# A change to a kernel

A Trainium2 kernel in Tile for eight cores. Each change is traced through the code before it is run; then its result is given, and at the end why.

## The inputs

From the reference program:

~~~python
kernel_name = 'mk_prb_d2_jaxref_r4_730af6'
~~~

The reference program's inputs, by name, type and shape, before any split over the cores:

~~~text
L0_attn_x: bfloat16 [1, 4096, 256]
L0_attn_W_q: bfloat16 [256, 256]
L0_attn_W_k: bfloat16 [256, 256]
L0_attn_W_v: bfloat16 [256, 256]
L0_attn_W_g: bfloat16 [256, 256]
L0_attn_W_o: bfloat16 [256, 256]
L0_attn_log_decay: bfloat16 [256]
L0_ffn_expert_sel: bfloat16 [16, 256]
L0_ffn_keys: bfloat16 [16, 256, 128]
L0_ffn_values: bfloat16 [16, 128, 256]
L1_attn_Wg: bfloat16 [4, 256, 256]
L1_attn_bg: bfloat16 [4, 256]
L1_attn_Wv: bfloat16 [4, 256, 256]
L1_attn_bv: bfloat16 [4, 256]
L1_attn_Wd: bfloat16 [4, 256, 256]
L1_attn_bd: bfloat16 [4, 256]
L1_attn_gate_W: bfloat16 [256, 4]
L1_ffn_gate_w: bfloat16 [8, 256]
L1_ffn_gate_b: bfloat16 [8]
L1_ffn_expert_bias: bfloat16 [8]
L1_ffn_w1: bfloat16 [8, 256, 1024]
L1_ffn_b1: bfloat16 [8, 1024]
L1_ffn_w2: bfloat16 [8, 1024, 256]
L1_ffn_b2: bfloat16 [8, 256]
~~~

## The kernel

This version passes the check below.

~~~python
from contextlib import ExitStack
import concourse.bass as bass
import concourse.tile as tile
from concourse import mybir
from concourse.libnrt import PhysicalAddress
from concourse.replica_groups import get_dma_mask_from_physical, logical_to_physical_core_id
BF = mybir.dt.bfloat16
F32 = mybir.dt.float32
F16 = mybir.dt.float16
I32 = mybir.dt.int32
A = mybir.AluOpType
ACT = mybir.ActivationFunctionType
AX = mybir.AxisListType
NT = 4
NB = 15
NS = NB * 64
PAIRS = [range(b, min(b + 2, NB)) for b in range(0, NB, 2)]
class Pinned:
    on = False
    def __init__(self, tc, engine):
        self.tc, self.engine = tc, engine
    def __getattr__(self, name):
        call = getattr(self.engine, name)
        def pinned(*args, **kw):
            ins = call(*args, **kw)
            return self.tc.keep_in_program_order(ins) if self.on else ins
        return pinned
GROUPS = [list(range(8))]
def input_shard_spec():
    return {"L0_attn_x": (None, ("core_a", "core_b", "hbm"), None)}
def kernel(tc, ins, outs):
    nc = tc.nc
    ins = {k: v[:] for k, v in ins.items()}
    out = outs[0]
    Pinned.on = False
    PE, DVE, AC = (Pinned(tc, e) for e in (nc.tensor, nc.vector, nc.scalar))
    x_in = ins["L0_attn_x"]
    pid = nc.vector.partition_id()
    with ExitStack() as st:
        cp = st.enter_context(tc.sbuf_pool(name="const", bufs=1))
        wp = st.enter_context(tc.sbuf_pool(name="work", bufs=1))
        sp = st.enter_context(tc.sbuf_pool(name="stream", bufs=3))
        zp = st.enter_context(tc.sbuf_pool(name="zs", bufs=5))
        dp = st.enter_context(tc.tile_pool(name="dram", bufs=1, space=bass.MemoryType.DRAM))
        pm = st.enter_context(tc.psum_pool(name="pm", bufs=4))
        pa = st.enter_context(tc.psum_pool(name="pa", bufs=1))
        ps = st.enter_context(tc.psum_pool(name="ps", bufs=2))
        def sb(shape, dt, name, pool=wp, tag=None):
            return pool.tile(shape, dt, name=name, tag=tag or name)
        def mm(o, l, r, start, stop):
            return PE.matmul(o, l, r, start=start, stop=stop, skip_group_check=True)
        def after(later, earlier, kind=mybir.DependencyClass.NoSync):
            tc.add_manual_dep(later.ins, earlier.ins.name, mybir.DependencyInfo(kind, mybir.DependencyReason.DATA), reason="queue order")
        x = sb([128, NT, 256], BF, "x")
        xr = x_in[0].rearrange("(j p) d -> p j d", p=128)
        nc.sync.dma_start(out=x[:, 0:2], in_=xr[:, 0:2])
        nc.scalar.dma_start(out=x[:, 2:4], in_=xr[:, 2:4])
        W5 = sb([128, 5, 2, 256], BF, "W5", cp)
        w5 = {}
        for i, n in enumerate(("q", "k", "g", "v", "o")):
            src = ins["L0_attn_W_" + n]
            w5[n] = W5[:, i]
            nc.sync.dma_start(out=w5[n], in_=src.rearrange("(o p) d -> p o d", p=128) if n == "o" else src.rearrange("(p o) d -> p o d", o=2))
        sm24 = sb([24, 256], BF, "sm24", cp)
        nc.scalar.dma_start(out=sm24[0:16, :], in_=ins["L0_ffn_expert_sel"])
        nc.scalar.dma_start(out=sm24[16:24, :], in_=ins["L1_ffn_gate_w"])
        ld = sb([128, 1], BF, "ld", cp)
        nc.scalar.dma_start(out=ld[:], in_=ins["L0_attn_log_decay"][0:1].partition_broadcast(128))
        keys = sb([128, 16, 2, 128], BF, "keys", tag="T4a")
        for q in range(2):
            nc.sync.dma_start(out=keys[:, q * 8:(q + 1) * 8], in_=ins["L0_ffn_keys"][q * 8:(q + 1) * 8].rearrange("e (p k) h -> p e k h", k=2))
        vals = sb([128, 16, 256], BF, "vals", tag="T4b")
        def load_vals(q):
            return nc.sync.dma_start(out=vals[:, q * 8:(q + 1) * 8], in_=ins["L0_ffn_values"][q * 8:(q + 1) * 8].rearrange("e h v -> h e v"))
        load_vals(0)
        ones = sb([128, 128], BF, "ones", cp)
        nc.vector.memset(ones[:], 1.0)
        mhalf = sb([128, NT], F32, "mhalf", cp)
        nc.vector.memset(mhalf[:], -0.5)
        warm = sb([128, 1], F32, "warm", cp)
        nc.scalar.activation(out=warm[:], in_=mhalf[:, 0:1], func=ACT.Sigmoid)
        pw = ps.tile([128, 4, 128], F32, name="pt")
        for i in range(8):
            mm(pw[:], ones[:], ones[:].unsqueeze(1).broadcast_to([128, 4, 128]), start=True, stop=True)
        ident = sb([128, 128], BF, "ident", cp)
        nc.gpsimd.affine_select(out=ident[:], in_=ones[:], pattern=[[1, 128]], compare_op=A.is_equal, fill=0.0, base=0, channel_multiplier=-1)
        class LN:
            def __init__(self, src, name):
                self.src = src
                self.last = None
                self.xn = sb([128, NT, 256], BF, name + "xn")
                self.xT = sb([128, 2, 512], BF, name + "xT")
                self.mv = sb([128, NT, 2], F32, name + "mv")
                self.rs = sb([128, NT], F32, name + "rs")
            def stats(self, js):
                for j in js:
                    st6 = sp.tile([128, 6], F32, name="st6")
                    bn = nc.vector.bn_stats(out=st6[:], in_=self.src[:, j])
                    if j == js[0] and self.last is not None:
                        after(bn, self.last)
                    nc.vector.bn_aggr(out=self.mv[:, j], in_=st6[:])
                s = slice(js[0], js[-1] + 1)
                self.last = nc.vector.tensor_scalar(out=self.rs[:, s], in0=self.mv[:, s, 1], scalar1=1e-5, scalar2=None, op0=A.add)
                nc.gpsimd.tensor_tensor(out=self.rs[:, s], in0=self.rs[:, s], in1=mhalf[:, s], op=A.pow)
            def norm(self, js):
                for j in js:
                    nc.vector.tensor_scalar(out=self.xn[:, j], in0=self.src[:, j], scalar1=self.mv[:, j, 0:1], scalar2=self.rs[:, j:j + 1], op0=A.subtract, op1=A.mult)
            def turn(self, js, copy):
                n = len(js)
                ptt = ps.tile([128, 2, n, 128], BF, name="pt")
                for i, j in enumerate(js):
                    for k in range(2):
                        PE.transpose(ptt[:, k, i], self.xn[:, j, k::2], ident[:])
                return copy(out=self.xT[:, :, js[0] * 128:(js[-1] + 1) * 128], in_=ptt[:].rearrange("p k j t -> p k (j t)"))
        smT = sb([128, 2, 136], BF, "smT", cp)
        pt = ps.tile([128, 2, 136], F32, name="pt")
        for k in range(2):
            mm(pt[:, k, 0:128], sm24[:, k::2], ident[0:24, 0:16].unsqueeze(1).broadcast_to([24, 8, 16]), start=(k == 0), stop=False)
            mm(pt[:, k, 128:136], sm24[:, k::2], ident[0:24, 16:24], start=False, stop=(k == 1))
        nc.scalar.copy(out=smT[:], in_=pt[:])
        Msb = sb([128, 2, 256], BF, "Msb", cp)
        pM = pm.tile([128, 2, 256], F32, name="mm")
        for d1 in range(2):
            for o in range(2):
                mm(pM[:, d1], w5["q"][:, o, d1::2], w5["k"][:, o], start=(d1 == 0 and o == 0), stop=(d1 == 1 and o == 1))
        nc.scalar.copy(out=Msb[:], in_=pM[:])
        ln1 = LN(x, "a")
        for js in ((0, 1), (2, 3)):
            ln1.stats(js)
        for js, copy in (((0, 1), nc.scalar.copy), ((2, 3), nc.vector.tensor_copy)):
            ln1.norm(js)
            last_x = ln1.turn(js, copy)
        xT = ln1.xT
        wT = {}
        for n in ("v", "g", "o"):
            t = sb([128, 2, 256], BF, "wT_" + n, cp)
            pt = pa.tile([128, 2, 256], BF, name="pt_" + n, tag="acc1" if n == "g" else "acc0")
            for o in range(2):
                for k in range(2):
                    nc.tensor.transpose(pt[:, k, o * 128:(o + 1) * 128], w5[n][:, o, k::2], ident[:])
            (nc.scalar.copy if n == "g" else nc.vector.tensor_copy)(out=t[:], in_=pt[:])
            wT[n] = t
        m01 = sb([128, 128], BF, "m01", cp)
        nc.gpsimd.affine_select(out=m01[:], in_=ones[:], pattern=[[1, 128]], compare_op=A.is_ge, fill=0.0, base=0, channel_multiplier=-1)
        nc.gpsimd.affine_select(out=m01[:], in_=m01[:], pattern=[[-32, 4], [0, 32]], compare_op=A.is_ge, fill=0.0, base=0, channel_multiplier=1)
        dec = sb([128, 1], F32, "dec", cp)
        nc.scalar.activation(out=dec[:], in_=ld[:], func=ACT.Sigmoid)
        dmask = sb([128, 128], F32, "dmask", cp)
        dstep = sb([128, 128], F32, "dstep", cp)
        ds_ = nc.vector.tensor_scalar(out=dstep[:], in0=m01[:], scalar1=dec[:], scalar2=None, op0=A.mult)
        after(ds_, last_x)
        nc.vector.tensor_tensor_scan(out=dmask[:], data0=dstep[:], data1=ident[:], initial=0.0, op0=A.mult, op1=A.add)
        U = sb([128, 128], BF, "U", cp)
        nc.gpsimd.affine_select(out=U[:], in_=ones[:], pattern=[[1, 128]], compare_op=A.is_ge, fill=0.0, base=-1, channel_multiplier=-1)
        def iota(shape, dt, name, pattern, base, cm):
            t = sb(shape, dt, name, cp)
            nc.gpsimd.iota(t[:], pattern=pattern, base=base, channel_multiplier=cm, allow_small_or_imprecise_dtypes=True)
            return t
        iot = iota([128, NS], F16, "iot", [[1, NS]], 0, 0)
        k64 = iota([128, 7], F32, "k64", [[64, 7]], 64, 0)
        e64 = iota([128, 8], F32, "e64", [[64, 8]], 0, 0)
        eb = iota([128, 8], F32, "eb", [[-64, 8]], 448, 0)
        sidx = iota([128, 8], F32, "sidx", [[128, 8]], 0, 1)
        bidx = iota([128, 8], F32, "bidx", [[1, 8]], 0, 0)
        rsel = sb([128, 8, 9], BF, "rsel", cp)
        nc.gpsimd.affine_select(out=rsel[:], in_=ones[:, 0:72].rearrange("p (r i) -> p r i", i=9), pattern=[[1, 8], [-1, 9]], compare_op=A.is_equal, fill=0.0, base=0, channel_multiplier=0)
        rev = iota([128, 8], F32, "rev", [[-1, 8]], 8, 0)
        id16 = sb([128, 128], F16, "id16", cp)
        nc.gpsimd.tensor_copy(out=id16[:], in_=ident[:])
        f8 = sb([64, 8], F32, "f8", cp)
        f8_ = nc.vector.tensor_reduce(out=f8[:], in_=ident[0:64, 0:64].rearrange("p (e f) -> p f e", e=8), axis=AX.X, op=A.add)
        e8 = sb([64, 8], F32, "e8", cp)
        e8_ = nc.vector.tensor_reduce(out=e8[:], in_=ident[0:64, 0:64].rearrange("p (e f) -> p e f", e=8), axis=AX.X, op=A.add)
        nc.vector.tensor_tensor(out=e8[:], in0=e8[:], in1=bidx[0:64], op=A.mult)
        after(f8_, ds_)
        after(e8_, f8_)
        mysel = sb([128, 9], BF, "mysel", cp)
        my_ = nc.vector.tensor_copy(out=mysel[:], in_=rsel[:].rearrange("p r i -> p (r i)")[:, bass.ds(pid * 9, 9)])
        after(my_, e8_)
        pdv = sb([64, 1], F32, "pdv", cp)
        nc.vector.tensor_reduce(out=pdv[:], in_=e8[:], axis=AX.X, op=A.add)
        b24 = sb([24, 128], BF, "b24", cp)
        for i, n in enumerate(("bg", "bv", "bd")):
            nc.gpsimd.dma_start(out=b24[i * 8:(i + 1) * 8, :], in_=ins["L1_attn_" + n].rearrange("m (h p) -> (m h) p", p=128))
        b1n = sb([128, 128], BF, "b1n", cp)
        nc.gpsimd.memset(b1n[64:128], 0.0)
        nc.gpsimd.dma_start(out=b1n[0:64], in_=ins["L1_ffn_b1"].rearrange("e (f p) -> (e f) p", p=128))
        y = sb([128, 8, 256], BF, "y")
        nc.gpsimd.memset(y[64:128, 7], 0.0)
        nc.gpsimd.dma_start(out=y[64:72, 7], in_=ins["L1_ffn_b2"])
        gW = sb([128, 2, 4], BF, "gW", cp)
        nc.gpsimd.dma_start(out=gW[:], in_=ins["L1_attn_gate_W"].rearrange("(p k) m -> p k m", k=2))
        gb = sb([128, 2, 8], BF, "gb", cp)
        nc.gpsimd.dma_start(out=gb[:, 0], in_=ins["L1_ffn_gate_b"].partition_broadcast(128))
        nc.gpsimd.dma_start(out=gb[:, 1], in_=ins["L1_ffn_expert_bias"].partition_broadcast(128))
        gbs = sb([128, 12], F32, "gbs", cp)
        nc.gpsimd.memset(gbs[:, 8:12], 0.0)
        nc.gpsimd.tensor_tensor(out=gbs[:, 0:8], in0=gb[:, 0], in1=gb[:, 1], op=A.add)
        bT = sb([128, 88], F32, "bT", cp)
        r1 = sb([128, NT, 256], F32, "r1")
        for j in range(NT):
            nc.gpsimd.tensor_scalar(out=r1[:, j], in0=x[:, j], scalar1=ln1.mv[:, j, 0:1], scalar2=ln1.rs[:, j:j + 1], op0=A.subtract, op1=A.mult)
            nc.gpsimd.tensor_tensor(out=r1[:, j], in0=r1[:, j], in1=x[:, j], op=A.add)
        selT = sb([128, 512], BF, "selT")
        p = pm.tile([128, 512], F32, name="mm")
        for k in range(2):
            mm(p[:], smT[:, k, 0:128], xT[:, k], start=(k == 0), stop=(k == 1))
        nc.scalar.activation(out=selT[:], in_=p[:], func=ACT.Sigmoid)
        wa = {}
        for n in ("Wg", "Wv", "Wd"):
            wa[n] = sb([128, 4, 2, 256], BF, "a" + n, cp)
        def load_wa(m2, names=("Wg", "Wv", "Wd")):
            return [nc.sync.dma_start(out=wa[n][:, m2 * 2:m2 * 2 + 2], in_=ins["L1_attn_" + n][m2 * 2:m2 * 2 + 2].rearrange("m (p k) e -> p m k e", k=2)) for n in names]
        selb = [sb([128, 8, 512], BF, f"selb{i}", tag=("T10", "S0")[i]) for i in range(2)]
        last_val = load_vals(1)
        def spread(es):
            return [nc.vector.stream_shuffle(out=selb[e // 8][:, e % 8].bitcast(F32), in_=selT[:].bitcast(F32), mask=[e] * 32) for e in es]
        spread(range(6))
        def after_sel(d):
            after(d, last_val)
        for d in load_wa(0) + load_wa(1):
            after_sel(d)
        w1 = sb([128, 8, 2, 1024], BF, "w1", cp)
        w2 = sb([128, 8, 8, 256], BF, "w2", cp)
        for e in range(0, 8, 2):
            after_sel(nc.sync.dma_start(out=w1[:, e:e + 2], in_=ins["L1_ffn_w1"][e:e + 2].rearrange("e (p k) f -> p e k f", k=2)))
            after_sel(nc.sync.dma_start(out=w2[:, e:e + 2], in_=ins["L1_ffn_w2"][e:e + 2].rearrange("e (f p) d -> p e f d", p=128)))
        YT = sb([128, 2, 512], BF, "YT")
        gate = sb([128, 2, 512], BF, "gate")
        for o in range(2):
            p = pm.tile([128, 512], F32, name="mm")
            for k in range(2):
                mm(p[:], Msb[:, k, o::2], xT[:, k], start=(k == 0), stop=(k == 1))
            nc.scalar.copy(out=YT[:, o], in_=p[:])
        V = sb([128, NT, 256], BF, "V")
        for j2 in range(2):
            p = pm.tile([128, 2, 256], F32, name="mm")
            for j in range(2):
                for k in range(2):
                    jj = j2 * 2 + j
                    mm(p[:, j], xT[:, k, jj * 128:(jj + 1) * 128], wT["v"][:, k], start=(j == 0 and k == 0), stop=(j == 1 and k == 1))
            nc.scalar.copy(out=V[:, j2 * 2:j2 * 2 + 2], in_=p[:])
        for o in range(2):
            p = pm.tile([128, 512], F32, name="mm")
            for k in range(2):
                mm(p[:], wT["g"][:, k, o * 128:(o + 1) * 128], xT[:, k], start=(k == 0), stop=(k == 1))
            nc.scalar.activation(out=gate[:, o], in_=p[:], func=ACT.Sigmoid)
        ST = sb([128, NT, 128], BF, "ST")
        p = pm.tile([128, NT, 128], F32, name="mm")
        for j in range(NT):
            for k in range(2):
                mm(p[:, j], xT[:, k, j * 128:(j + 1) * 128], YT[:, k, j * 128:(j + 1) * 128], start=(j == 0 and k == 0), stop=(j == NT - 1 and k == 1))
        st_ = nc.vector.tensor_tensor(out=ST[:], in0=p[:], in1=dmask[:].unsqueeze(1).broadcast_to([128, NT, 128]), op=A.mult)
        for d in spread(range(6, 8)):
            after(d, st_)
        acc = [pa.tile([128, 2, 256], F32, name=f"acc{i}") for i in range(2)]
        scT = sb([128, 16, 512], BF, "scT", tag="T2")
        x1 = sb([128, NT, 256], F32, "x1")
        ln2 = LN(x1, "b")
        xT2 = ln2.xT
        def scores(hf, groups=range(8)):
            ts = slice(hf * 256, hf * 256 + 256)
            for e2 in groups:
                p = pm.tile([128, 2, 256], F32, name="mm")
                for i in range(2):
                    for k in range(2):
                        mm(p[:, i], keys[:, e2 * 2 + i, k], xT[:, k, ts], start=(i == 0 and k == 0), stop=(i == 1 and k == 1))
                o = scT[:, e2 * 2:e2 * 2 + 2, ts]
                sl = selb[e2 // 4][:, e2 % 4 * 2:e2 % 4 * 2 + 2, ts]
                if e2 % 2 or hf == 0:
                    nc.scalar.activation(out=o, in_=p[:], func=ACT.Relu)
                    nc.vector.tensor_tensor(out=o, in0=o, in1=sl, op=A.mult)
                else:
                    nc.vector.scalar_tensor_tensor(out=o, in0=p[:], scalar=0.0, in1=sl, op0=A.max, op1=A.mult)
        def val(j):
            o_ = acc[j % 2][:, j // 2]
            for o in range(2):
                mm(o_, gO[:, o, j * 128:(j + 1) * 128], wT["o"][:, o], start=(j < 2 and o == 0), stop=False)
            for e in range(16):
                mm(o_, scT[:, e, j * 128:(j + 1) * 128], vals[:, e], start=False, stop=(e == 15))
        def resid(j):
            nc.vector.tensor_tensor(out=x1[:, j], in0=acc[j % 2][:, j // 2], in1=r1[:, j], op=A.add)
        def ln2_of(j):
            resid(j)
            ln2.stats((j,))
            ln2.norm((j,))
        scores(0, range(2))
        gO = sb([128, 2, 512], BF, "gO")
        for o in range(2):
            p = pm.tile([128, NT, 128], F32, name="mm")
            for j in range(NT):
                mm(p[:, j], V[:, j, o * 128:(o + 1) * 128], ST[:, j], start=(j == 0), stop=(j == NT - 1))
            gO_ = nc.vector.tensor_tensor(out=gO[:, o], in0=p[:].rearrange("p j t -> p (j t)"), in1=gate[:, o], op=A.mult)
        scores(0, range(2, 4))
        for d in spread(range(8, 10)):
            after(d, gO_)
        scores(0, range(4, 5))
        for d in spread(range(10, 12)):
            after(d, gO_)
        for d in spread(range(12, 16)):
            after(d, gO_)
        scores(0, range(5, 8))
        PE.on = True
        def turn(j):
            ln2.turn((j,), nc.scalar.copy)
        scores(1, range(2))
        val(0)
        ln2_of(0)
        val(1)
        ln2_of(1)
        scores(1, range(2, 8))
        turn(0)
        val(2)
        ln2_of(2)
        turn(1)
        pt = ps.tile([128, 88], BF, name="pt")
        PE.transpose(pt[:, 0:24], b24[:], ident[0:24, 0:24])
        PE.transpose(pt[:, 24:88], b1n[0:64], ident[0:64, 0:64])
        nc.scalar.copy(out=bT[:], in_=pt[:])
        val(3)
        ln2_of(3)
        turn(2)
        xn2 = ln2.xn
        hA = sb([128, 2, 8, 512], BF, "hA", tag="T2")
        hs, Ac = hA[:, 0], hA[:, 1]
        snd = sb([128, 2, 8], F32, "snd")
        rcv = sb([128, 8, 16], F32, "rcv")
        SRC = (("Wg", ACT.Sigmoid), ("Wv", ACT.Tanh), ("Wd", ACT.Sigmoid))
        Z = [None] * 8
        def gate_v(c, lo, hi):
            zg, zv, _, xs = (t[:, lo:hi] for t in Z[c])
            (nc.gpsimd if c < 4 else DVE).tensor_tensor(out=xs, in0=zg, in1=zv, op=A.mult)
        def proj(c, lo, hi, between=()):
            m, h = c // 2, c % 2
            if Z[c] is None:
                Z[c] = [zp.tile([128, 512], F32 if n == "Wd" else BF, name="z" + n, bufs=5 if n == "Wd" else 4) for n, _ in SRC] + [zp.tile([128, 512], BF, name="xs")]
            n_ = hi - lo
            fit = 512 // n_
            banks = [pm.tile([128, 512], F32, name="mm") for _ in range(0, 3, fit)]
            pz = [banks[i // fit][:, i % fit * n_:(i % fit + 1) * n_] for i in range(3)]
            for i, (n, f) in enumerate(SRC):
                first, last = i % fit == 0, i % fit == fit - 1 or i == 2
                for k in range(2):
                    mm(pz[i], wa[n][:, m, k, h * 128:(h + 1) * 128], xT2[:, k, lo:hi], start=(k == 0 and first), stop=(k == 1 and last))
                for work in between[i:i + 1]:
                    work()
            for i, (n, f) in enumerate(SRC):
                AC.activation(out=Z[c][i][:, lo:hi], in_=pz[i], func=f, bias=bT[:, i * 8 + c:i * 8 + c + 1])
            if c < 4:
                gate_v(c, lo, hi)
            a = Z[c][2][:, lo:hi]
            if c < 4:
                nc.gpsimd.tensor_scalar(out=a, in0=a, scalar1=0.998, scalar2=0.001, op0=A.mult, op1=A.add)
            else:
                AC.activation(out=a, in_=a, func=ACT.Copy, scale=0.998, bias=0.001)
        def scan_h(c, lo=0, hi=512):
            return DVE.tensor_tensor_scan(out=hs[:, c, lo:hi], data0=Z[c][2][:, lo:hi], data1=Z[c][3][:, lo:hi], initial=hs[:, c, lo - 1:lo] if lo else 0.0, op0=A.mult, op1=A.add)
        def scan_a(c):
            DVE.tensor_tensor_scan(out=Ac[:, c], data0=Z[c][2][:], data1=Z[c][2][:], initial=1.0, op0=A.mult, op1=A.bypass)
        def scan(c):
            scan_h(c)
            scan_a(c)
        def tails(c):
            return (nc.gpsimd if c < 6 else DVE).tensor_copy(out=snd[:, :, c], in_=hA[:, :, c, 511])
        def weigh(c):
            e = nc.gpsimd if c < 7 else DVE
            for i in range(2):
                e.tensor_tensor(out=hA[:, i, c], in0=hA[:, i, c], in1=combb[:, c // 2], op=A.mult)
        def add_up(c):
            nc.gpsimd.tensor_tensor(out=hs[:, c], in0=hs[:, c], in1=hs[:, c - 2], op=A.add)
        lg = sb([128, NT, 12], F32, "lg")
        def logits():
            p = pa.tile([128, NT, 12], F32, name="plg", tag="acc0")
            for j in range(NT):
                for k in range(2):
                    mm(p[:, j, 0:8], xT2[:, k, j * 128:(j + 1) * 128], smT[:, k, 128:136], start=(j == 0 and k == 0), stop=False)
                    mm(p[:, j, 8:12], xT2[:, k, j * 128:(j + 1) * 128], gW[:, k], start=False, stop=(j == NT - 1 and k == 1))
            nc.vector.tensor_tensor(out=lg[:], in0=p[:], in1=gbs[:].unsqueeze(1).broadcast_to([128, NT, 12]), op=A.add)
        proj(0, 0, 256)
        proj(1, 0, 384)
        proj(2, 0, 384, (lambda: ln2.turn((3,), nc.vector.tensor_copy), logits))
        proj(0, 256, 512)
        proj(1, 384, 512)
        def top1(v, n, name):
            mx = sb([128, NT], F32, name + "mx")
            c = sb([128, NT, n], F32, name + "c")
            m2 = sb([128, NT], F32, name + "m2")
            hot = sb([128, NT, n], BF if n == 8 else F32, name + "h")
            def b(t):
                return t[:].unsqueeze(2).broadcast_to([128, NT, n])
            nc.vector.tensor_reduce(out=mx[:], in_=v, axis=AX.X, op=A.max)
            nc.vector.tensor_tensor(out=c[:], in0=v, in1=b(mx), op=A.is_equal)
            nc.vector.tensor_tensor(out=c[:], in0=c[:], in1=rev[:, 8 - n:8].unsqueeze(1).broadcast_to([128, NT, n]), op=A.mult)
            nc.vector.tensor_reduce(out=m2[:], in_=c[:], axis=AX.X, op=A.max)
            nc.vector.tensor_tensor(out=hot[:], in0=c[:], in1=b(m2), op=A.is_equal)
            return mx, hot
        _, oh = top1(lg[:, :, 0:8], 8, "oh")
        pr = pa.tile([128, NT + 1, 8], F32, name="prk", tag="acc1")
        seq = []
        for j in range(NT):
            seq += [(j, ones, i) for i in range(j)] + [(j, U, j)]
        seq += [(NT, ones, i) for i in range(NT)]
        for n, (j, l, i) in enumerate(seq):
            mm(pr[:, j], l[:], oh[:, i], start=(n == 0), stop=(n == len(seq) - 1))
        rk = sb([128, NT + 1, 8], F32, "rk")
        nc.vector.tensor_copy(out=rk[:], in_=pr[:])
        ge = sb([128, 8, 7], F32, "ge")
        nc.vector.tensor_tensor(out=ge[:], in0=rk[:, NT].unsqueeze(2).broadcast_to([128, 8, 7]), in1=k64[:].unsqueeze(1).broadcast_to([128, 8, 7]), op=A.is_gt)
        ob = sb([128, 8], F32, "ob")
        nc.vector.tensor_reduce(out=ob[:], in_=ge[:], axis=AX.X, op=A.add)
        c0 = sb([128, 8], F32, "c0")
        nc.vector.scalar_tensor_tensor(out=c0[:], in0=ob[:], scalar=-64.0, in1=eb[:], op0=A.mult, op1=A.add)
        oi = sb([128, 8], F32, "oi")
        nc.vector.tensor_tensor_scan(out=oi[:], data0=ob[:], data1=ob[:], initial=0.0, op0=A.add, op1=A.bypass)
        ovr = sb([128, NT, 8], F32, "ovr")
        nc.vector.scalar_tensor_tensor(out=ovr[:], in0=rk[:, 0:NT], scalar=64.0, in1=oh[:], op0=A.is_ge, op1=A.mult)
        rke = sb([128, NT, 8], F32, "rke")
        nc.gpsimd.tensor_tensor(out=rke[:], in0=rk[:, 0:NT], in1=e64[:].unsqueeze(1).broadcast_to([128, NT, 8]), op=A.add)
        nc.gpsimd.tensor_tensor(out=rke[:], in0=rke[:], in1=oh[:], op=A.mult)
        le = sb([64, 7, 8], F32, "le")
        nc.vector.tensor_tensor(out=le[:], in0=oi[0:64].unsqueeze(1).broadcast_to([64, 7, 8]), in1=bidx[0:64, 0:7].unsqueeze(2).broadcast_to([64, 7, 8]), op=A.is_le)
        ef = sb([64, 7], F32, "ef")
        ef_ = nc.vector.tensor_reduce(out=ef[:], in_=le[:], axis=AX.X, op=A.add)
        eidx = sb([1, 7], I32, "eidx")
        nc.vector.tensor_scalar(out=eidx[:], in0=ef[0:1], scalar1=7.0, scalar2=None, op0=A.min)
        cst = sb([128, 8], F32, "cst")
        cst_ = nc.vector.scalar_tensor_tensor(out=cst[:], in0=oi[:], scalar=64.0, in1=c0[:], op0=A.mult, op1=A.add)
        def b8(t):
            return t[:].unsqueeze(1).broadcast_to([128, NT, 8])
        po = sb([128, NT, 8], F32, "po")
        po_ = nc.vector.tensor_tensor(out=po[:], in0=ovr[:], in1=b8(cst), op=A.mult)
        base = sb([128, NT], F32, "base")
        base_ = nc.vector.tensor_reduce(out=base[:], in_=rke[:], axis=AX.X, op=A.add)
        after(base_, po_)
        after(ef_, po_)
        pos = sb([128, NT], F32, "pos")
        nc.vector.tensor_reduce(out=pos[:], in_=po[:], axis=AX.X, op=A.add)
        nc.vector.tensor_tensor(out=pos[:], in0=pos[:], in1=base[:], op=A.add)
        cp16 = sb([128, NT, 8], F16, "cp16")
        nc.gpsimd.memset(cp16[:], 0.0)
        nc.gpsimd.tensor_copy(out=cp16[:, :, 4], in_=pos[:])
        P = []
        for j in range(NT):
            t = sb([128, NS], BF, f"P{j}", tag=("YT", "gate", "V", "gO")[j])
            last_P = nc.vector.tensor_scalar(out=t[:], in0=iot[:], scalar1=pos[:, j:j + 1], scalar2=None, op0=A.is_equal)
            P.append(t)
        W = [None] * NB
        ovb = sb([128, 7, 8], F32, "ovb")
        for e in range(8):
            W[e] = (w1[:, e], w2[:, e], bT[:, 24 + e * 8:32 + e * 8], e * 64)
        stags = ["T4a", "T4b", "S0"]
        def load_overflow(b, hold=None):
            rv = nc.sync.value_load(eidx[0:1, b:b + 1], min_val=0, max_val=7)
            if b < 3:
                sg = sb([128, 4096], BF, f"sg{b}", tag=stags[b])
                a1 = sg[:, 0:2048].rearrange("p (k f) -> p k f", k=2)
                a2 = sg[:, 2048:4096].rearrange("p (f d) -> p f d", f=8)
            else:
                a1, a2 = w1[:, b - 3], w2[:, b - 3]
            d = nc.sync.dma_start(out=a1, in_=ins["L1_ffn_w1"][bass.ds(rv, 1)].rearrange("o (p k) f -> p (o k) f", k=2))
            d2 = nc.sync.dma_start(out=a2, in_=ins["L1_ffn_w2"][bass.ds(rv, 1)].rearrange("o (f p) d -> p (o f) d", p=128))
            if hold is not None:
                after(d2, hold, mybir.DependencyClass.Sync)
            W[8 + b] = (a1, a2, ovb[:, b], 512 + b * 64)
            return d
        g4 = lg[:, :, 8:12]
        t1, h1 = top1(g4, 4, "g1")
        g4b = sb([128, NT, 4], F32, "g4b")
        nc.vector.scalar_tensor_tensor(out=g4b[:], in0=h1[:], scalar=-3e38, in1=g4, op0=A.mult, op1=A.add)
        t2, h2 = top1(g4b[:], 4, "g2")
        dlt = sb([128, NT], F32, "dlt")
        wA = sb([128, NT], F32, "wA")
        wB = sb([128, NT], F32, "wB")
        nc.vector.tensor_tensor(out=dlt[:], in0=t1[:], in1=t2[:], op=A.subtract)
        nc.scalar.activation(out=wA[:], in_=dlt[:], func=ACT.Sigmoid)
        nc.scalar.activation(out=wB[:], in_=dlt[:], func=ACT.Sigmoid, scale=-1.0)
        nc.vector.tensor_tensor(out=h1[:], in0=h1[:], in1=wA[:].unsqueeze(2).broadcast_to([128, NT, 4]), op=A.mult)
        nc.vector.tensor_tensor(out=h2[:], in0=h2[:], in1=wB[:].unsqueeze(2).broadcast_to([128, NT, 4]), op=A.mult)
        nc.vector.tensor_tensor(out=cp16[:, :, 0:4], in0=h1[:], in1=h2[:], op=A.add)
        for c, lo in ((2, 384), (3, 0)):
            proj(c, lo, 512)
        ev = [sb([128, 8, 256], BF, f"ev{j}", cp, tag=("aWg", "aWv", "aWd", "W5")[j]) for j in range(NT)]
        car = sb([128, 3, 8, 9], F32, "car")
        DVE.memset(car[:, 0:2], 0.0)
        cin = sb([128, 8], F32, "cin")
        dg = sb([128, 8, 128], BF, "dg", tag="axn")
        def open_exchange():
            return st.enter_context(tc.collective(replica_groups=GROUPS, shared_outs=[rcv[:]] + [t[:] for t in ev], sems=1 + NT))
        def carries():
            cc.remote_dma_broadcast_einops(rcv[:], snd[:].rearrange("p i c -> p (i c)"), remote_sem=cc.sems[0], repeat="R p f -> S p R f")
            cc.wait_inc(cc.sems[0], 16, acquire=[rcv[:]])
        def carry_in(fill):
            fill = iter(fill)
            for i in range(2):
                DVE.tensor_copy(out=car[:, 1 - i, :, 1:9], in_=rcv[:, :, i * 8:i * 8 + 8].rearrange("p r c -> p c r"))
            next(fill)()
            cf = [car[:, i].rearrange("p c r -> p (c r)") for i in range(3)]
            DVE.tensor_tensor_scan(out=cf[2], data0=cf[0], data1=cf[1], initial=0.0, op0=A.mult, op1=A.add)
            next(fill)()
            DVE.tensor_tensor(out=car[:, 2], in0=car[:, 2], in1=mysel[:].unsqueeze(1).broadcast_to([128, 8, 9]), op=A.mult)
            next(fill)()
            DVE.tensor_reduce(out=cin[:], in_=car[:, 2], axis=AX.X, op=A.add)
            next(fill)()
            for c in range(8):
                if c not in (2, 5, 7):
                    DVE.tensor_scalar(out=dg[:, c], in0=ident[:], scalar1=cin[:, c:c + 1], scalar2=None, op0=A.mult)
                else:
                    AC.activation(out=dg[:, c], in_=ident[:], func=ACT.Copy, scale=cin[:, c:c + 1])
        xg = [sb([128, NS], BF, f"xg{k}", tag=("x", "axT")[k]) for k in range(2)]
        def gather(lo, hi):
            for k in range(2):
                p = pm.tile([128, 512], F32, name="mm")
                for j in range(NT):
                    mm(p[:, 0:hi - lo], xn2[:, j, k::2], P[j][:, lo:hi], start=(j == 0), stop=(j == NT - 1))
                AC.copy(out=xg[k][:, lo:hi], in_=p[:, 0:hi - lo])
        def up(b, bias_on="DVE"):
            a1, a2, bias, lo = W[b]
            ph = pm.tile([128, 8, 64], F32, name="mm")
            for f in range(8):
                for k in range(2):
                    mm(ph[:, f], a1[:, k, f * 128:(f + 1) * 128], xg[k][:, lo:lo + 64], start=(f == 0 and k == 0), stop=(f == 7 and k == 1 and bias_on != "PE"))
            hT = sp.tile([128, 8, 64], BF, name="hT", bufs=6)
            if bias_on == "PE":
                mm(ph[:], b1n[:], bsel[:, b - 8].unsqueeze(2).broadcast_to([128, 8, 64]), start=False, stop=True)
                AC.activation(out=hT[:], in_=ph[:], func=ACT.Relu)
            elif bias_on == "ACT":
                for f in range(8):
                    AC.activation(out=hT[:, f], in_=ph[:, f], func=ACT.Relu, bias=bias[:, f:f + 1])
            else:
                hb = sp.tile([128, 8, 64], BF, name="hb", bufs=2)
                DVE.tensor_tensor(out=hb[:], in0=ph[:], in1=bias.unsqueeze(2).broadcast_to([128, 8, 64]), op=A.add)
                AC.activation(out=hT[:], in_=hb[:], func=ACT.Relu)
            return hT
        def down(s_, hts):
            py = ps.tile([128, 256], F32, name="pt")
            for f in range(8):
                for i, hT in enumerate(hts):
                    mm(py[i * 64:(i + 1) * 64], hT[:, f], W[PAIRS[s_][i]][1][:, f], start=(f == 0), stop=(f == 7))
            n = 64 * len(hts)
            AC.copy(out=y[0:n, s_], in_=py[0:n])
        eh = sb([64, 7], F32, "eh")
        bsel = sb([128, 7, 8], BF, "bsel")
        nc.gpsimd.memset(bsel[64:128], 0.0)
        PT = sb([128, 8, 512], BF, "PT", tag="T10")
        nc.gpsimd.memset(PT[64:128, 7], 0.0)
        combb = sb([128, 4, 512], F16, "combb", tag="r1")
        posb = sb([128, 512], F16, "posb", tag="ST")
        cpT = sb([8, 512], F16, "cpT", tag="selT")
        def comb_rows(m):
            p = pa.tile([128, NT, 128], F32, name="pcb", tag="acc0")
            for j in range(NT):
                mm(p[:, j], cp16[:, j, m:m + 1].broadcast_to([128, 128]), id16[:], start=(j == 0), stop=(j == NT - 1))
            AC.copy(out=combb[:, m], in_=p[:].rearrange("p j t -> p (j t)"))
        def token_rows():
            p = pa.tile([128, NT, 128], F32, name="pcp", tag="acc1")
            for j in range(NT):
                mm(p[0:8, j], cp16[:, j], id16[:], start=(j == 0), stop=(j == NT - 1))
            AC.copy(out=cpT[:], in_=p[0:8].rearrange("p j t -> p (j t)"))
            for m in (4, 1, 2, 3):
                d = nc.sync.dma_start(out=combb[:, m] if m < 4 else posb[:], in_=cpT[m:m + 1, :].unsqueeze(1).broadcast_to([1, 128, 512]))
            return d
        def place(s_):
            n = 64 * len(PAIRS[s_])
            DVE.tensor_scalar(out=PT[0:n, s_], in0=posb[0:n], scalar1=sidx[0:n, s_:s_ + 1], scalar2=None, op0=A.is_equal)
        def tok(j):
            return slice(j * 128, (j + 1) * 128), acc2[j % 2][:, j // 2]
        def add_hs(j, c):
            ts, o = tok(j)
            mm(o[:, c % 2 * 128:(c % 2 + 1) * 128], hs[:, c, ts], ident[:], start=False, stop=False)
        def add_carry(j, c):
            ts, o = tok(j)
            mm(o[:, c % 2 * 128:(c % 2 + 1) * 128], Ac[:, c, ts], dg[:, c], start=False, stop=False)
        def scatter(j, s_, stop=False):
            ts, o = tok(j)
            mm(o, PT[:, s_, ts], y[:, s_], start=(j < 2 and s_ == 0), stop=stop)
        def pair(s_):
            down(s_, [H[b] for b in PAIRS[s_]])
        H = {}
        Pinned.on = True
        after(scan_h(0), last_P)
        scan_a(0)
        proj(4, 0, 512)
        comb_rows(0)
        load_overflow(0)
        rows_ = token_rows()
        after(load_overflow(1), rows_)
        load_overflow(2)
        pt = ps.tile([128, 512], BF, name="pt")
        for j in range(NT):
            PE.transpose(pt[64:72, j * 128:(j + 1) * 128], oh[:, j], ident[:])
        gather(0, 512)
        tails(0)
        weigh(0)
        gather(512, NS)
        scan(1)
        tails(1)
        weigh(1)
        scan_h(2)
        H[0] = up(0, "ACT")
        DVE.tensor_scalar(out=eh[:], in0=ef[:], scalar1=pdv[:], scalar2=None, op0=A.is_equal)
        DVE.tensor_tensor(out=bsel[0:64], in0=eh[:].unsqueeze(2).broadcast_to([64, 7, 8]), in1=f8[:].unsqueeze(1).broadcast_to([64, 7, 8]), op=A.mult)
        H[1] = up(1)
        scan_a(2)
        scan_h(3)
        for s_ in range(4):
            place(s_)
        for s_ in range(4):
            c = 2 + s_
            if s_ < 3:
                proj(5 + s_, 0, 512)
            if s_ == 0:
                AC.copy(out=PT[64:72, 7], in_=pt[64:72])
            tails(c)
            weigh(c)
            add_up(c)
            if s_ < 3:
                pair(s_)
                if s_ < 2:
                    load_overflow(3 + 2 * s_)
                    if s_ == 0:
                        load_overflow(4)
                H[2 * s_ + 2] = up(2 * s_ + 2)
                H[2 * s_ + 3] = up(2 * s_ + 3)
            if s_ == 0:
                pbs = pa.tile([128, 7, 8], F32, name="pbs", tag="acc0")
                mm(pbs[:], b1n[:], bsel[:], start=True, stop=True)
                AC.copy(out=ovb[:], in_=pbs[:])
            if s_ == 3:
                H[10] = up(10, "ACT")
                H[8] = up(8)
                H[9] = up(9)
                scan_h(6)
                pair(3)
                H[11] = up(11, "ACT")
            gate_v(4 + s_, 0, 512)
            scan_a(3 + s_)
            if s_ != 2:
                scan_h(4 + s_)
        cc = open_exchange()
        acc2 = [pa.tile([128, 2, 256], F32, name=f"acc{i}") for i in range(2)]
        tails(6)
        weigh(6)
        H[12] = up(12, "ACT")
        pair(4)
        H[13] = up(13, "PE")
        scan_a(7)
        snd_ = tails(7)
        carries()
        load_overflow(6)
        pair(5)
        for s_ in range(4, 6):
            place(s_)
        H[14] = up(14)
        weigh(7)
        for s_ in range(4):
            scatter(0, s_)
        pair(6)
        for c in (6, 7):
            add_up(c)
        for j in range(2):
            for s_ in range(0 if j else 4, 6):
                scatter(j, s_)
        carry_in([lambda: place(6), lambda: place(7), lambda: None, lambda: None])
        pair(7)
        for j in range(2):
            scatter(j, 6)
        for j in range(NT):
            ts, o = tok(j)
            for s_ in range(7 if j < 2 else 0, 7):
                scatter(j, s_)
            for c in range(8):
                add_carry(j, c)
            for c in (6, 7):
                add_hs(j, c)
            scatter(j, 7, j >= 2)
            DVE.tensor_tensor(out=ev[j][:, 0], in0=o, in1=x1[:, j], op=A.add)
        outr = out[0].rearrange("(r j p) d -> j p r d", r=8, p=128)
        for arm in tc.SwitchCoreId([mybir.EngineType.Pool, mybir.EngineType.SP]):
            r = arm.logical % 8
            first = arm.logical - r
            phys = [logical_to_physical_core_id(first + q, arm.node_id_4) for q in range(8)]
            masks = [get_dma_mask_from_physical(ph, phys[0]) for ph in phys]
            if r:
                pa_ = PhysicalAddress.from_phys(phys[0], node_id=arm.node_id_4)
                for j in range(NT):
                    cc.remote_dma(ev[j][:, r], ev[j][:, 0], remote_sem=cc.sems[1 + j], pid=pa_.pnc, routing_id=pa_.rid, dma_engine_mask=masks[r])
            else:
                for j in range(NT):
                    cc.wait_inc(cc.sems[1 + j], sum(m.bit_count() for m in masks[1:]), acquire=[ev[j][:, 1:8]])
                def store(j, lo, hi):
                    nc.sync.dma_start(out=outr[j][:, lo:hi], in_=ev[j][:, lo:hi])
                store(0, 0, 1)
                for j in range(NT):
                    if j + 1 < NT:
                        store(j + 1, 0, 1)
                    store(j, 1, 8)
~~~

## The check

Each version is built for the chip and then run in the instruction-level simulator with its race detector on. The run must end, and the outputs must be finite and agree with the reference within bounds. A version can fail by a data race, a semaphore race, a deadlock, NaN or inf, wrong values, a read of memory that it has not written, or a refusal by the build. The simulator fills memory that was never written with NaN and refuses most reads of bytes that still belong to an earlier tile. Tile gives a tile its slot at its first write; tiles of one tag take their slots in the order in which the code first writes them, while other ready work may be reordered; a deadlock over slots is found when the kernel is built.

## Change 1, to the kernel above

~~~diff
--- before.py
+++ after.py
@@ -272,12 +272,14 @@
                     nc.vector.tensor_tensor(out=o, in0=o, in1=sl, op=A.mult)
                 else:
                     nc.vector.scalar_tensor_tensor(out=o, in0=p[:], scalar=0.0, in1=sl, op0=A.max, op1=A.mult)
-        def val(j):
+        def val(j, between={}):
             o_ = acc[j % 2][:, j // 2]
             for o in range(2):
                 mm(o_, gO[:, o, j * 128:(j + 1) * 128], wT["o"][:, o], start=(j < 2 and o == 0), stop=False)
             for e in range(16):
                 mm(o_, scT[:, e, j * 128:(j + 1) * 128], vals[:, e], start=False, stop=(e == 15))
+                if e in between:
+                    between[e]()
         def resid(j):
             nc.vector.tensor_tensor(out=x1[:, j], in0=acc[j % 2][:, j // 2], in1=r1[:, j], op=A.add)
         def ln2_of(j):
@@ -317,9 +319,8 @@
         PE.transpose(pt[:, 0:24], b24[:], ident[0:24, 0:24])
         PE.transpose(pt[:, 24:88], b1n[0:64], ident[0:64, 0:64])
         nc.scalar.copy(out=bT[:], in_=pt[:])
-        val(3)
+        val(3, {13: lambda: turn(2)})
         ln2_of(3)
-        turn(2)
         xn2 = ln2.xn
         hA = sb([128, 2, 8, 512], BF, "hA", tag="T2")
         hs, Ac = hA[:, 0], hA[:, 1]
@@ -368,6 +369,10 @@
                 e.tensor_tensor(out=hA[:, i, c], in0=hA[:, i, c], in1=combb[:, c // 2], op=A.mult)
         def add_up(c):
             nc.gpsimd.tensor_tensor(out=hs[:, c], in0=hs[:, c], in1=hs[:, c - 2], op=A.add)
+        def finish(c):
+            tails(c)
+            weigh(c)
+            add_up(c)
         lg = sb([128, NT, 12], F32, "lg")
         def logits():
             p = pa.tile([128, NT, 12], F32, name="plg", tag="acc0")
@@ -376,10 +381,11 @@
                     mm(p[:, j, 0:8], xT2[:, k, j * 128:(j + 1) * 128], smT[:, k, 128:136], start=(j == 0 and k == 0), stop=False)
                     mm(p[:, j, 8:12], xT2[:, k, j * 128:(j + 1) * 128], gW[:, k], start=False, stop=(j == NT - 1 and k == 1))
             nc.vector.tensor_tensor(out=lg[:], in0=p[:], in1=gbs[:].unsqueeze(1).broadcast_to([128, NT, 12]), op=A.add)
-        proj(0, 0, 256)
+        proj(0, 0, 384)
         proj(1, 0, 384)
-        proj(2, 0, 384, (lambda: ln2.turn((3,), nc.vector.tensor_copy), logits))
-        proj(0, 256, 512)
+        ln2.turn((3,), nc.vector.tensor_copy)
+        logits()
+        proj(0, 384, 512)
         proj(1, 384, 512)
         def top1(v, n, name):
             mx = sb([128, NT], F32, name + "mx")
@@ -477,7 +483,7 @@
         nc.vector.tensor_tensor(out=h1[:], in0=h1[:], in1=wA[:].unsqueeze(2).broadcast_to([128, NT, 4]), op=A.mult)
         nc.vector.tensor_tensor(out=h2[:], in0=h2[:], in1=wB[:].unsqueeze(2).broadcast_to([128, NT, 4]), op=A.mult)
         nc.vector.tensor_tensor(out=cp16[:, :, 0:4], in0=h1[:], in1=h2[:], op=A.add)
-        for c, lo in ((2, 384), (3, 0)):
+        for c, lo in ((2, 0), (3, 0)):
             proj(c, lo, 512)
         ev = [sb([128, 8, 256], BF, f"ev{j}", cp, tag=("aWg", "aWv", "aWd", "W5")[j]) for j in range(NT)]
         car = sb([128, 3, 8, 9], F32, "car")
@@ -610,10 +616,8 @@
                 proj(5 + s_, 0, 512)
             if s_ == 0:
                 AC.copy(out=PT[64:72, 7], in_=pt[64:72])
-            tails(c)
-            weigh(c)
-            add_up(c)
             if s_ < 3:
+                finish(c)
                 pair(s_)
                 if s_ < 2:
                     load_overflow(3 + 2 * s_)
@@ -629,12 +633,14 @@
                 H[10] = up(10, "ACT")
                 H[8] = up(8)
                 H[9] = up(9)
+                scan_a(5)
+                finish(c)
                 scan_h(6)
                 pair(3)
                 H[11] = up(11, "ACT")
             gate_v(4 + s_, 0, 512)
-            scan_a(3 + s_)
             if s_ != 2:
+                scan_a(3 + s_)
                 scan_h(4 + s_)
         cc = open_exchange()
         acc2 = [pa.tile([128, 2, 256], F32, name=f"acc{i}") for i in range(2)]
~~~

### Trace

1. The hunks in order.
 - `val` gains `between={}`, called after the matmul of the matching `e`. It touches PE order only.
 - `val(3, {13: lambda: turn(2)})` replaces the later `turn(2)`: `ps` tag `pt`, `xT2` columns 256:384, and the open group in `acc[1][:, 1]`.
 - `finish(c)` bundles `tails`, `weigh` and `add_up`.
 - `proj(0, 0, 384)` replaces width 256. `ln2.turn((3,))` and `logits()` become plain statements, and the tail becomes `proj(0, 384, 512)`. `pm` banks, `Z[0]`, tag `acc0` and `xT2` are touched.
 - `proj(2, 0, 512)` runs whole, after `top1`; its early 0:384 part is gone.
 - In the last loop `finish(c)` runs for s_ 0..2, and for s_ = 3 it follows a new `scan_a(5)`. `scan_a(3 + s_)` moves under `if s_ != 2`.

2. Names. `turn(j)` is defined just after `PE.on = True`, before `val(3, ...)`, and the lambda runs at trace time, so the name exists. `finish` reads `tails`, `weigh` and `add_up`, all defined above it. `weigh` needs `combb`, which is bound before the loop calls `finish`. The unmutated default `{}` is harmless.

3. Does `turn(2)` inside `val(3)` damage the open accumulation? `o_` is `acc[1][:, 1]`, in a `pa` bank. `ptt` comes from `ps`, another bank. By the Trainium skill's PSUM page, a transpose of 2-byte elements clears has_written bits as `first_mm` does, but only over the bank it writes. The matmuls for e = 14 and 15, with `start=False`, therefore still find acc1's bits set. The sum is kept.

4. Can PE, now held in order, block for ever at e = 13? The transposes read `xn[:, 2]`, made by `ln2_of(2)`: `resid(2)` reads acc0 after `val(2)`, then come stats, the gpsimd pow and norm. None of these needs `val(3)`. The `ps` slot: with two slots the order is turn(0), turn(1), the bias `pt`, turn(2). turn(2) takes the slot of turn(1), freed by that turn's `nc.scalar.copy`, which waits only on earlier transposes. No cycle. `ln2_of(3)` still follows all 16 matmuls of `val(3)`, through `resid(3)`'s read of acc1.

5. Shapes of `proj(0, 0, 384)`: n_ = 384 and fit = 1, so three `pm` banks, each 384 of 512 fp32 columns. For each i, `first` and `last` are both true, so every bank begins with start at k = 0 and stops at k = 1. It reads `xT2` 0:384; columns 0:128, 128:256 and 256:384 come from turns 0, 1 and 2, all written earlier in the code, so the tracked dependency holds it. `proj(1, 0, 384)` needs three more of four `pm` slots; two come free when `proj(0)`'s activations have read their banks. Those activations need `bT`, copied from the `pt` transposed before `val(3)`. Closed.

6. Tail: `proj(0, 384, 512)` has n_ = 128, fit = 4 and one bank. Slices are 0:128, 128:256, 256:384; `first` only at i = 0, `last` at i = 2. Start clears the bank once; slices 1 and 2 find clear bits on disjoint columns and overwrite, then accumulate. This matches the skill's idiom for groups sharing a bank. `Z[0]` is covered by 0:384 plus 384:512, with no gap and no second in-place scaling of any column.

7. `ln2.turn((3,), ...)` now precedes `logits()` at top level. It writes `xT2` 384:512, which `logits` reads for j = 3 and the two tails read next. `plg` under tag `acc0` waits for `acc[0]`'s last reader, `resid(2)`, independent of later PE work. `pr` under `acc1` waits for `resid(3)`, which comes from `val(3)`. PE may stall for norm(3), but DVE's norm(3) waits on nothing behind that stall.

8. Does the delayed `proj(2)` upset the Z slots? `zWg` and `zWv` have four, `zWd` and `xs` five. First writes still run 0, 1, 2, 3, then 4. `Z[2]` is written whole, 0:512, before `scan_h(2)` reads it. `Z[4]`'s Wg takes `Z[0]`'s slot after `gate_v(0)`; `Z[5]`, `Z[6]` and `Z[7]` take those of 1, 2 and 3, whose `gate_v` calls sit inside their own `proj`. `zWd` and `xs` of 5, 6 and 7 reuse 0, 1 and 2, whose last readers `scan_a(0..2)` and `scan_h(0..2)` stand before the loop.
 PE order is now `pr`, then `proj(2)`, then `proj(3)`. `pr` waits for `oh` from `lg`, made by the earlier logits. No loop.

9. The last loop by hand.
 - s_ = 0: `finish(2)`, with scan_h(2) and scan_a(2) done before the loop; later `gate_v(4)`, `scan_a(3)`, `scan_h(4)`.
 - s_ = 1: `finish(3)`, with scan_h(3) before the loop and scan_a(3) at s_ = 0; later `gate_v(5)`, `scan_a(4)`, `scan_h(5)`.
 - s_ = 2: `finish(4)`; `gate_v(6)`; neither scan.
 - s_ = 3: `up(10)`, `up(8)`, `up(9)`, `scan_a(5)`, `finish(5)`, `scan_h(6)`, pair(3), `up(11)`, `gate_v(7)`, `scan_a(6)`, `scan_h(7)`.
 Each `scan_a` for 3 to 6 runs exactly once; `scan_a(7)` is after the loop. Is `hA[:, 1, 5]` read unwritten? `scan_a(5)` is the line directly before `finish(5)`, and `scan_h(5)` was at s_ = 1. `scan_h(6)` has `gate_v(6)` from s_ = 2.

10. Could `finish(5)` weigh before a scan, or its tail take weighed values? `tails(5)` comes before `weigh(5)` in code on the same bytes, so the tracked write-after-read orders them. `add_up(5)` reads `hs[:, 3]`, finished at s_ = 1. Later `add_up(7)` reads `hs[:, 5]`, after `finish(5)`. `carries()` reads `snd`, whose columns are all written before it.

11. Could the moved `scan_a(5)` deadlock pinned DVE? Before it DVE adds bias for `up(8)` and `up(9)`, waiting on PE and the overflow weights, not on `finish(5)`. PE's next work, `pair(3)`, uses H[6] and H[7]. Live `hT` tiles are 6, 7, 10, 8, 9: five of six slots, and the sixth goes to H[11] after pair(3). Holding `Z[5]`'s slots longer blocks nobody, since c = 10 does not exist.

12. Engine legality: gpsimd in `finish(5)` handles SBUF only (`snd`, `hA`, `combb`). No new operand reaches PSUM on gpsimd, and no tile grows. Semaphore counts in the collective are unchanged.

13. Forecast: no fault found. The riskiest new access is the weighing and tail of `Ac[:, 5]` after its scan was moved; the `scan_a(5)` directly above `finish(5)` closes it. Next is the transposes amid `val(3)`, closed by `ptt` lying in a `ps` bank. The version should pass.

Verdict before the run: it passes the check (chance of passing: 91 in 100).

### Result

The version passed the check.

## Why change 1 passed

A near version read memory that it had not written, or went out of bounds:

~~~text
concourse.bass_interp.WorkerFailure: Worker process crashed during simulation: 1 (exit code 1), 2 (exit code 1), 3 (exit code 1), 4 (exit code 1), 5 (exit code 1), 6 (exit code 1), 7 (exit code 1), 8 (exit code 1)
Worker 1 raised RuntimeError: Attempt to read data for sbuf tensor hA_622 (id: 78) accessed memory that's potentially conflicting with
- scT_371 (line 49, id: 67)
(The other workers' errors are in this exception's `raised`, and on stderr.)
~~~

From that version to this one:

~~~diff
--- before.py
+++ after.py
@@ -370,4 +370,8 @@
         def add_up(c):
             nc.gpsimd.tensor_tensor(out=hs[:, c], in0=hs[:, c], in1=hs[:, c - 2], op=A.add)
+        def finish(c):
+            tails(c)
+            weigh(c)
+            add_up(c)
         lg = sb([128, NT, 12], F32, "lg")
         def logits():
@@ -613,8 +617,6 @@
             if s_ == 0:
                 AC.copy(out=PT[64:72, 7], in_=pt[64:72])
-            tails(c)
-            weigh(c)
-            add_up(c)
             if s_ < 3:
+                finish(c)
                 pair(s_)
                 if s_ < 2:
@@ -633,4 +635,5 @@
                 H[9] = up(9)
                 scan_a(5)
+                finish(c)
                 scan_h(6)
                 pair(3)
~~~

The place most easily broken is the last trip, s_ = 3, where c = 5. `finish(c)` runs `tails(5)`, which reads `hA[:, :, 5, 511]`, so both `hs` and `Ac`, and then `weigh(5)`, which reads and rewrites both rows. `hs[:, 5]` exists from `scan_h(5)` at s_ = 1. `Ac[:, 5]` gets its first write from `scan_a(5)`. The change took it out of trip 2, because `scan_a(3 + s_)` now stands under `if s_ != 2`, and put it in trip 3 after `H[9] = up(9)`. What keeps this right is that `finish(c)` is the line directly after `scan_a(5)`.

The near version had the same `scan_a(5)` but kept `tails(c)`, `weigh(c)`, `add_up(c)` near the top of each trip. In trip 3 they came before it in the code, so no write of `Ac[:, 5]` preceded the read for Tile to order. `hA` takes the slot of `scT` (both `tag="T2"`), so those bytes still belonged to `scT`. The message names exactly this pair, `hA_622` and `scT_371`; that the first offending read is `tails(5)` is likely, since no instruction is named.

The kernel before the change was protected by `scan_a(3 + s_)` at s_ = 2. The deciding rule, that most reads of bytes that still belong to an earlier tile are refused, comes from the check and the message.

The trace in hindsight. Only a count is wrong: step 4 speaks of all 16 matmuls of `val(3)`, which issues 18, two with `gO` and 16 with `vals`; nothing turns on it. Step 9 decided it: run by hand, the loop gives one `scan_a` for each of 3 to 6, and `scan_a(5)` stands directly before `finish(5)`. Step 10 adds that tail precedes weighing in the code. The near run confirms that this was the real risk. The pass settles, for the build and the simulator, the stalls considered in steps 4, 7, 8 and 11 and the transposes placed inside `val(3)` in step 3. It settles nothing about a chip, which is not run.

To carry over. When a loop's writer is moved to a later trip or later in a trip, run each trip by hand and check that every reader of that slice, helpers such as `tails` and `weigh` included, still comes after the write in the code.
